# A change to a kernel

A Trainium2 kernel in raw Bass. Each change is traced through the code before it is run; then its result is given, and at the end why.

## The inputs

The reference program's inputs, by name, type and shape:

~~~text
x: float32 [8, 256, 128]
ctx_1024: float32 [8, 256, 128]
g_xattn: float32 [2]
g_ffn: float32 [2]
L0_xattn_Wq: float32 [128, 128]
L0_xattn_Wk: float32 [128, 128]
L0_xattn_Wv: float32 [128, 128]
L0_xattn_lambda_q1: float32 [4]
L0_xattn_lambda_q2: float32 [4]
L0_xattn_lambda_k1: float32 [4]
L0_xattn_lambda_k2: float32 [4]
L0_ffn_gate_w: float32 [128, 8]
L0_ffn_gate_b: float32 [8]
L0_ffn_w1: float32 [8, 128, 512]
L0_ffn_b1: float32 [8, 512]
L0_ffn_w2: float32 [8, 512, 128]
L0_ffn_b2: float32 [8, 128]
L1_xattn_ln_l_w: float32 [128]
L1_xattn_ln_l_b: float32 [128]
L1_xattn_ln_c_w: float32 [128]
L1_xattn_ln_c_b: float32 [128]
L1_xattn_Wq: float32 [128, 1024]
L1_xattn_Wkv: float32 [128, 2048]
L1_xattn_Wo: float32 [1024, 128]
L1_xattn_bo: float32 [128]
L1_ffn_W_lin: float32 [128, 128]
L1_ffn_b_lin: float32 [128]
L1_ffn_gate_w: float32 [8, 128]
L1_ffn_left: float32 [8, 128, 4]
L1_ffn_right: float32 [8, 4, 128]
~~~

## The kernel

This version passes the check below. Parts that the changes do not touch are left out, as marked.

~~~python
from contextlib import ExitStack
from math import exp
import concourse.bass as bass
from concourse import mybir
F32 = mybir.dt.float32
BF16 = mybir.dt.bfloat16
F16 = mybir.dt.float16
F32R = mybir.dt.float32r
ALU = mybir.AluOpType
ACT = mybir.ActivationFunctionType
AX = mybir.AxisListType
P = 128
BATCH, SEQ, DIM = 8, 256, 128
TILES = BATCH * SEQ // P
TPB = SEQ // P
BANK = 512
TPK = BANK // P
CHUNKS = TILES // TPK
EPS = 1e-5
SUBW, HEADS_A, HEADW_A = 4, 16, 8
ROWT, GROUPS = 4, 8
Q_PARTS = (0, 0, 0, 1, 1, 2)
K_PARTS = (0, 1, 2, 0, 1, 0)
PAIRS = len(Q_PARTS)
KROWS = PAIRS * SUBW
MROWS = 2
SLOTS = 3
VPARTS = 3
VCOLS = VPARTS * HEADW_A + 1
LAMBDA_INIT = 0.8
SCALE_A = SUBW ** -0.5
PRING = 8
LAG = 5
A_TILES = ROWT * GROUPS
B_TILES = 2 * GROUPS
QUARTER = 4
HALF = GROUPS // 2
LOADS = 2 * ROWT + 1
COMBINE_LINKS = 7
COMBINE_AT = 8
EXPERTS, CAP, FF = 8, 80, 512
FCH = FF // P
EROWS = EXPERTS * CAP
ECH = EROWS // P
EHALF = EROWS // 2
def lo_on_vector(bt):
    return bt % 4 == 3
LO_V = sum(lo_on_vector(t) for t in range(B_TILES))
LO_G = B_TILES - LO_V
WIDE, HEADS_B, HEADW_B = 1024, 16, 64
PAIRS_B = HEADS_B // 2
SCALE_B = HEADW_B ** -0.5
CLIP = 11.0
RING_B = 4
LAG_B = 2
HEADC_B = HEADW_B + 1
VMID_B, VLOW_B = HEADC_B, HEADC_B + HEADW_B
VCOLS_B = VLOW_B + HEADW_B
AHEAD_B = 2
JOBS_V = 4
V_AT = 2
RING_QK = 4
JOBS_FIRST = [("qk", 0)] + [("v", j) for j in range(JOBS_V)] + [("qk", 1)]
def jobs_with(m, last):
    jobs = [] if last and m + AHEAD_B >= PAIRS_B else [("qk", (m + AHEAD_B) % PAIRS_B, (m + AHEAD_B) // PAIRS_B)]
    if not last and 0 <= m - V_AT < JOBS_V:
        jobs.append(("v", m - V_AT, 1))
    return jobs
JOBS_B = sum(len(jobs_with(m, False)) for m in range(PAIRS_B))
assert JOBS_B % 2 == 0 and len(JOBS_FIRST) % 2 == 0
def job_count(b, m, last=False):
    return b * JOBS_B + (len(JOBS_FIRST) + sum(len(jobs_with(i, last)) for i in range(m)))
def jobs_for_pair(b, m, last=False):
    if m >= AHEAD_B:
        return job_count(b, m - AHEAD_B, last) + 1
    if isinstance(b, int) and b == 0:
        return JOBS_FIRST.index(("qk", m)) + 1
    return job_count(b - 1, PAIRS_B - AHEAD_B + m) + 1
RANK = 4
ER = EXPERTS * RANK
class Chain:
    def __init__(self, eng, sem):
        self.eng, self.sem, self.n, self.base = eng, sem, 0, 0
    def mark(self, ins):
        ins.then_inc(self.sem, 1)
        self.n += 1
    def follow(self):
        self.eng.wait_ge(self.sem, self.base + self.n)
    def link(self, ins):
        self.mark(ins)
        self.follow()
def batches(eng, step, chain=None, links=0):
    step(0, 0, 0, True, False)
    turns = (BATCH - 2) // SLOTS
    with eng.Fori(0, turns) as i:
        if chain:
            start, chain.base = chain.n, i * (SLOTS * links)
        for j in range(1, SLOTS + 1):
            step(i * SLOTS + j, j % SLOTS, i + j // SLOTS, False, False)
    if chain:
        assert chain.n - start == SLOTS * links
        chain.n, chain.base = start + turns * SLOTS * links, 0
    step(BATCH - 1, (BATCH - 1) % SLOTS, (BATCH - 1) // SLOTS, False, True)
def batch_pairs(eng, step, chain=None, links=0):
    step(0, 0, True, False)
    turns = (BATCH - 2) // 2
    with eng.Fori(0, turns) as i:
        if chain:
            start, chain.base = chain.n, i * (2 * links)
        for j in (1, 2):
            step(i * 2 + j, j % 2, False, False)
    if chain:
        assert chain.n - start == 2 * links
        chain.n, chain.base = start + turns * 2 * links, 0
    step(BATCH - 1, (BATCH - 1) % 2, False, True)
def build(nc, I, out):
    with ExitStack() as ctx:
        def sb(name, shape, dt=F32, scope=ctx):
            return scope.enter_context(nc.sbuf_tensor(name, shape, dt))
        def sem(name):
            return ctx.enter_context(nc.semaphore(name))
        ps = ctx.enter_context(nc.psum_tensor("ps", [P, 8, BANK], F32))
        BANK_A, BANK_B, BANK_O, BANK_M = (0, 1), (2, 4), 6, 7
# ... lines 124 to 160 left out
        before = sb("before", [P, P], BF16)
# ... lines 162 to 164 left out
        vp = sb("vp", [P, TILES, HEADS_A, VCOLS], BF16, attn0)
        qaug = [sb(f"qaug{i}", [P, GROUPS, SEQ], BF16, attn0) for i in range(SLOTS)]
        kaug = [sb(f"kaug{i}", [P, GROUPS, ROWT, SEQ], BF16, attn0) for i in range(SLOTS)]
        vbuf = [sb(f"vbuf{i}", [P, TPB, HEADS_A, VCOLS], BF16, attn0) for i in range(SLOTS)]
        nmax = [sb(f"nmax{i}", [P, TPB, ROWT, HALF], F32, attn0) for i in range(2)]
# ... lines 170 to 177 left out
        parts = sb("parts", [P, 2, 3, TILES * P], BF16, early)
        res = sb("res", [P, 2, BANK], F32, early)
        mfill = sb("mfill", [ROWT * MROWS * GROUPS, 2, BANK], BF16, early)
        v32 = sb("v32", [P, TILES, DIM], F32, early)
        vres = xn
# ... lines 183 to 223 left out
        v1 = [sb(f"v1_{i}", [P, TPB, HEADS_B, VCOLS_B], BF16, attn1) for i in range(2)]
        v1res = [sb(f"v1res{i}", [P, BANK], F32, attn1) for i in range(2)]
        pclip = [sb(f"pclip{i}", [P, TPB, 2, SEQ], F32, attn1) for i in range(RING_B)]
        pclo = [sb(f"pclo{i}", [P, TPB, 2, SEQ], F16, attn1) for i in range(RING_B)]
# ... lines 228 to 247 left out
        qk_dram = nc.dram_tensor("qk_dram", [2, ROWT, (KROWS + MROWS) * GROUPS, TILES * P], BF16).ap()
# ... lines 249 to 254 left out
        qk_split = sem("qk_split")
        qk_first, qk_rest = sem("qk_first"), sem("qk_rest")
        fill_ready, slot_clear = sem("fill_ready"), sem("slot_clear")
        v_cast, v_split = sem("v_cast"), sem("v_split")
# ... lines 259 to 297 left out
        JOBS = [("w", 0)] + [(what, c) for c in range(CHUNKS) for what in ("cT", "xT", "q", "k", "v")]
        job_at = {job: n for n, job in enumerate(JOBS)}
        def hi_of(k):
            return pexp[k % PRING][:].bitcast(BF16).rearrange("p r n (t two) -> p r n t two", two=2)[:, :, :, :, 1]
        def clip_hi_of(m):
            return pclip[m % RING_B][:].bitcast(BF16).rearrange("p n r (t two) -> p n r t two", two=2)[:, :, :, :, 1]
        def proj_bank(n):
            return ps[:, (5, 7)[n % 2], :]
        def qk_pieces(n, pair):
            bank, slot = proj_bank(n), pair % RING_QK
            rows = [slice(HEADW_B * r, HEADW_B * (r + 1)) for r in range(2)]
            return [([q[rows[r], r, :] for q in q_parts[slot]], bank[rows[r], 0:SEQ]) for r in range(2)] + \
                   [([k[:] for k in k_parts[slot]], bank[:, SEQ:2 * SEQ])]
        def v_piece(par, j, at):
            t, half = divmod(j, 2)
            return v1[par][:, t, 8 * half:8 * half + 8, at:at + HEADW_B]
        def by_head(bank):
            return bank.rearrange("p (h d) -> p h d", d=HEADW_B)
        def head_bank(k):
            return BANK_B[k % 2]
        @block.sync
        def _(sp):
            tok = lambda ap: ap.rearrange("b (t p) d -> p (b t) d", p=P)
            for c in range(CHUNKS):
                sp.dma_start(x[:, TPK * c:TPK * c + TPK, :], tok(I["x"])[:, TPK * c:TPK * c + TPK, :]).then_inc(ld_x, 16)
            for k, n in enumerate(("Wq", "Wk", "Wv")):
                sp.dma_start(w3[:, k, :], I["L0_xattn_" + n]).then_inc(ld_w, 16)
            sp.dma_start(cx[:], tok(I["ctx_1024"])).then_inc(ld_c, 16)
            for k, n in enumerate(("lambda_q1", "lambda_k1", "lambda_q2", "lambda_k2")):
                sp.dma_start(lam_in[:, k, :], I["L0_xattn_" + n].partition_broadcast(P)).then_inc(ld_small, 16)
            for k, n in enumerate(("g_xattn", "g_ffn")):
                sp.dma_start(gates[:, 2 * k:2 * k + 2], I[n].partition_broadcast(P)).then_inc(ld_small, 16)
            sp.dma_start(gate_w[:], I["L0_ffn_gate_w"]).then_inc(ld_ffn, 16)
            sp.dma_start(gate_b[:], I["L0_ffn_gate_b"].partition_broadcast(P)).then_inc(ld_ffn, 16)
            sp.dma_start(b1_in[:], I["L0_ffn_b1"].rearrange("e (c f) -> (e c) f", f=P)).then_inc(ld_ffn, 16)
            sp.dma_start(b2_in[:], I["L0_ffn_b2"]).then_inc(ld_ffn, 16)
            sp.dma_start(wq1[:], I["L1_xattn_Wq"]).then_inc(ld_l1, 16)
            sp.dma_start(wkv1[:], I["L1_xattn_Wkv"]).then_inc(ld_l1, 16)
            sp.dma_start(wo1[:], I["L1_xattn_Wo"].rearrange("(m p) d -> p m d", p=P)).then_inc(ld_l1, 16)
            for k, n in enumerate(("ln_l_w", "ln_l_b", "ln_c_w", "ln_c_b")):
                sp.dma_start(lnf[:, k:k + 1], I["L1_xattn_" + n].rearrange("(d o) -> d o", o=1)).then_inc(ld_l1, 16)
            sp.dma_start(bo1[:], I["L1_xattn_bo"].partition_broadcast(P)).then_inc(ld_l1, 16)
            sp.dma_start(wl_in[:], I["L1_ffn_W_lin"]).then_inc(ld_f1, 16)
            sp.dma_start(gw_in[:], I["L1_ffn_gate_w"]).then_inc(ld_f1, 16)
            sp.dma_start(gl[:, EXPERTS:].rearrange("p (e r) -> p e r", r=RANK),
                         I["L1_ffn_left"].rearrange("e d r -> d e r")).then_inc(ld_f1, 16)
            sp.dma_start(right_b[0:ER, :], I["L1_ffn_right"].rearrange("e r o -> (e r) o")).then_inc(ld_f1, 16)
            sp.dma_start(right_b[ER:ER + 1, :], I["L1_ffn_b_lin"].rearrange("(a d) -> a d", a=1)).then_inc(ld_f1, 16)
            sp.wait_ge(fill_ready, 1)
            for c in range(CHUNKS):
                for side in range(2):
                    sp.dma_start(qk_dram[side, :, KROWS * GROUPS:, BANK * c:BANK * c + BANK],
                                 mfill[:, side, :]).then_inc(qk_rest if c else qk_first, 16)
            def store_parts(cols, done, stored):
                for side, which in enumerate((Q_PARTS, K_PARTS)):
                    sp.wait_ge(qk_split, 2 * done - 1 + side)
                    for pair, part in enumerate(which):
                        rows = slice(pair * SUBW * GROUPS, (pair + 1) * SUBW * GROUPS)
                        sp.dma_start(qk_dram[side, :, rows, cols], parts[:, side, part, cols]).then_inc(stored, 16)
            store_parts(slice(0, BANK), 1, qk_first)
            sp.wait_ge(qk_first, 16 * 2 * (PAIRS + 1))
            sp.wait_ge(v_split, 1)
            def load_batch(b, s):
                for r in range(ROWT):
                    row = P // ROWT * r
                    for side, dst in enumerate((qaug[s][row:row + KROWS + MROWS, :, :],
                                                kaug[s][row:row + KROWS + MROWS, :, r, :])):
                        sp.dma_start(dst, qk_dram[side, r, :, bass.ds(b * SEQ, SEQ)].rearrange(
                            "(c g) t -> c g t", g=GROUPS)).then_inc(aug_loaded[s], 16)
                sp.dma_start(vbuf[s][:], vp[:, bass.ds(b * TPB, TPB), :, :]).then_inc(aug_loaded[s], 16)
            def m_rows(b, s, half):
                sp.wait_ge(m_copied, b * 2 + half + 1)
                for r in range(ROWT):
                    row = P // ROWT * r + KROWS
                    sp.dma_start(qaug[s][row:row + MROWS, HALF * half:HALF * half + HALF, :],
                                 mT[half][r * MROWS * HALF:(r + 1) * MROWS * HALF, :]).then_inc(m_loaded[s][half], 16)
            assert 2 * SEQ == BANK
            for b in range(2):
                sp.wait_ge(slot_clear, b + 1)
                load_batch(b, b)
            store_parts(slice(BANK, TILES * P), CHUNKS, qk_rest)
            m_rows(0, 0, 0)
            m_rows(0, 0, 1)
            sp.wait_ge(qk_rest, 16 * 2 * (PAIRS + CHUNKS - 1))
            sp.wait_ge(v_split, CHUNKS)
            sp.wait_ge(slot_clear, SLOTS)
            load_batch(2, 2)
            m_rows(1, 1, 0)
            with sp.Fori(0, (BATCH - 2) // SLOTS) as i:
                for j in range(1, SLOTS + 1):
                    b = i * SLOTS + j
                    m_rows(b, j % SLOTS, 1)
                    sp.wait_ge(pv_done, b * B_TILES)
                    load_batch(b + 2 if j < SLOTS else i * 2 + 5, (j + 2) % SLOTS)
                    m_rows(b + 1, (j + 1) % SLOTS, 0)
            m_rows(BATCH - 1, (BATCH - 1) % SLOTS, 1)
            sp.wait_ge(x1_ready, 1)
            sp.dma_start(w1[:], I["L0_ffn_w1"].rearrange("e d f -> d e f")).then_inc(ld_experts, 16)
            sp.dma_start(w2[:], I["L0_ffn_w2"].rearrange("e (c f) d -> f (e c) d", f=P)).then_inc(ld_experts, 16)
            def load_tokens(b, par):
                for side, src in enumerate((latT, cT)):
                    sp.dma_start(tok_b[par][:, side, :].rearrange("p (t n) -> p t n", n=P),
                                 src[:, bass.ds(b * TPB, TPB), :]).then_inc(batch_loaded[par], 16)
            sp.wait_ge(ctxT_out, CHUNKS)
            sp.wait_ge(xT_out, 2 * CHUNKS)
            load_tokens(0, 0)
            load_tokens(1, 1)
            with sp.Fori(0, (BATCH - 2) // 2) as i:
                for j in range(2):
                    sp.wait_ge(tok_split, i * 2 + (j + 1))
                    load_tokens(i * 2 + (j + 2), j)
            for c in range(CHUNKS):
                sp.wait_ge(lin_used, TPK * (c + 1))
                sp.dma_start(tok(out)[:, TPK * c:TPK * c + TPK, :], x[:, TPK * c:TPK * c + TPK, :]).then_inc(out_stored, 16)
            sp.wait_ge(out_stored, 16 * CHUNKS)
        @block.gpsimd
        def _(pool):
            c = Chain(pool, pool_self)
            c.link(nc.gpsimd.memset(ident[:], 0.0))
            c.link(nc.gpsimd.affine_select(out=ident[:], in_=ident[:], compare_op=ALU.not_equal, fill=1.0, base=0,
                                           pattern=[[-1, P]], channel_multiplier=1))
            nc.gpsimd.tensor_copy(identb[:], ident[:]).then_inc(consts_ready, 1)
            c.link(nc.gpsimd.memset(mfill[:, 0, :], 0.0))
            nc.gpsimd.memset(mfill[:, 1, :], 1.0).then_inc(fill_ready, 1)
            for s in range(SLOTS):
                nc.gpsimd.memset(qaug[s][:].bitcast(F32), 0.0)
# ... lines 424 to 443 left out
            nc.gpsimd.affine_select(out=before[:], in_=onesb[:], compare_op=ALU.is_gt, fill=0.0, base=0,
                                    pattern=[[1, P]], channel_multiplier=-1).then_inc(ffn_consts, 1)
            def step(b, s, turn, first, last):
                for k in range(B_TILES):
                    if not lo_on_vector(k):
                        pool.wait_ge(exp_done, b * B_TILES + k + 1)
                        nc.gpsimd.tensor_tensor(plo[k % PRING][:], pexp[k % PRING][:], hi_of(k), ALU.subtract).then_inc(lo_pool, 1)
            batches(pool, step)
# ... lines 452 to 467 left out
            def split_v(b, par, j):
                pool.wait_ge(v1_mid, b * JOBS_V + (j + 1))
                nc.gpsimd.tensor_tensor(v_piece(par, j, VLOW_B), by_head(v1res[j % 2][:]), v_piece(par, j, VMID_B),
                                        ALU.subtract).then_inc(v1_split, 1)
            for j in range(JOBS_V):
                split_v(0, 0, j)
            def step(b, par, first, last):
                for m in range(PAIRS_B):
                    pool.wait_ge(s_clip, b * PAIRS_B + (m + 1))
                    nc.gpsimd.tensor_tensor(pclo[m % RING_B][:], pclip[m % RING_B][:], clip_hi_of(m), ALU.subtract).then_inc(s_low, 1)
                    for what, j, ahead in jobs_with(m, last):
                        if what == "v":
                            split_v(b + ahead, 1 - par, j)
# ... lines 481 to 490 left out
        def _(pe):
            pe.wait_ge(consts_ready, 1)
            for n, (what, c) in enumerate(JOBS):
# ... lines 494 to 500 left out
                elif what in ("xT", "cT"):
                    if what == "xT":
                        pe.wait_ge(xn_ready, c + 1)
                    else:
                        pe.wait_ge(ld_c, 16)
                    src = xn if what == "xT" else cx
                    for t in range(TPK):
                        mm = nc.tensor.transpose(bank[:, P * t:P * t + P], src[:, TPK * c + t, :], ident[:])
                else:
                    need = {"q": ("xT", c), "k": ("cT", c), "v": ("cT", c)}[what]
                    pe.wait_ge(job_out, job_at[need] + 1)
                    if what == "v":
                        for t in range(TPK):
                            mm = nc.tensor.matmul(bank[:, P * t:P * t + P], cT[:, TPK * c + t, :], w3T[:, 2, :],
                                                  start=True, stop=True)
                    else:
                        src = (xT if what == "q" else cT)[:, TPK * c:TPK * c + TPK, :]
                        mm = nc.tensor.matmul(bank, w3T[:, 0 if what == "q" else 1, :], src, start=True, stop=True)
                mm.then_inc(job_full, 1)
            def score_a(b, s, a):
                g, r = a // ROWT, a % ROWT
                if not (isinstance(b, int) and b * A_TILES + a < 2):
                    pe.wait_ge(a_used, b * A_TILES + (a - 1))
                for t in range(TPB):
                    mm = nc.tensor.matmul(ps[:, BANK_A[a % 2], SEQ * t:SEQ * t + SEQ],
                                          qaug[s][:, g, P * t:P * t + P], kaug[s][:, g, r, :],
                                          start=True, stop=True)
                mm.then_inc(a_full, 1)
            def turn_max(b, half):
                pe.wait_ge(m_split, b * 2 + half + 1)
                if not (isinstance(b, int) and b * 2 + half < 1):
                    pe.wait_ge(m_copied, b * 2 + half)
                for t in range(TPB):
                    mm = nc.tensor.transpose(
                        ps[0:ROWT * MROWS * HALF, BANK_M, 0:SEQ // 2].bitcast(BF16)[:, P * t:P * t + P],
                        mpart[half][:, t, :, :, :], identb[:])
                mm.then_inc(m_turned, 1)
            def score_b(b, s, turn, k):
                g = k // 2
                if k == 0:
                    pe.wait_ge(aug_loaded[s], (turn + 1) * (16 * LOADS))
                    pe.wait_ge(m_loaded[s][0], (turn + 1) * (16 * ROWT))
                if k == B_TILES // 2:
                    pe.wait_ge(m_loaded[s][1], (turn + 1) * (16 * ROWT))
                if not (isinstance(b, int) and b * B_TILES + k < 2):
                    pe.wait_ge(exp_done, b * B_TILES + (k - 1))
                for t in range(TPB):
                    for r in range(2):
                        mm = nc.tensor.matmul(ps[:, head_bank(k) + r, SEQ * t:SEQ * t + SEQ],
                                              kaug[s][:, g, 2 * (k % 2) + r, P * t:P * t + P], qaug[s][:, g, :],
                                              start=True, stop=True)
                mm.then_inc(b_full, 1)
            def times_v(b, s, k):
                idx = b * B_TILES
                pe.wait_ge(exp_done, idx + (k + 1))
                g, q = k // 2, k // QUARTER
                dve_lo = sum(lo_on_vector(t) for t in range(k + 1))
                if lo_on_vector(k):
                    pe.wait_ge(lo_dve, b * LO_V + dve_lo)
                else:
                    pe.wait_ge(lo_pool, b * LO_G + (k + 1 - dve_lo))
                if k % QUARTER == 0 and not (isinstance(b, int) and b * 4 + q < 1):
                    pe.wait_ge(o_saved, b * 4 + q)
                for r in range(2):
                    h4 = 2 * (k % 2) + r
                    v = vbuf[s][:, :, (GROUPS * h4 + g) // 2, :]
                    for t in range(TPB):
                        at = ((t * ROWT + h4) * 2 + g % 2) * VCOLS
                        for nt in range(TPB):
                            for lo in range(2):
                                src = plo[k % PRING][:, r, nt, :] if lo else hi_of(k)[:, r, nt, :]
                                mm = nc.tensor.matmul(ps[:, BANK_O, at:at + VCOLS], src[:, P * t:P * t + P],
                                                      v[:, nt, :], start=nt == 0 and lo == 0,
                                                      stop=nt == TPB - 1 and lo == 1)
                mm.then_inc(pv_done, 1)
            def turn_x(src, n):
                for i in range(CHUNKS):
                    pe.wait_ge(xn_ready, CHUNKS * n + i + 1)
                    for t in range(TPK):
                        mm = nc.tensor.transpose(ps[:, i, P * t:P * t + P], src[:, TPK * i + t, :], ident[:])
                    mm.then_inc(xT_full, 1)
            pe.wait_ge(job_out, len(JOBS))
            pe.wait_ge(aug_loaded[0], 16 * LOADS)
            for a in range(A_TILES):
                score_a(0, 0, a)
                if a == A_TILES // 2 + 3:
                    turn_max(0, 0)
            turn_max(0, 1)
            def step(b, s, turn, first, last):
                for k in range(B_TILES):
                    if k == 1 and not first:
                        turn_max(b, 1)
                    score_b(b, s, turn, k)
                    if not last:
                        if k == 0:
                            pe.wait_ge(aug_loaded[(s + 1) % SLOTS], (turn + (s + 1) // SLOTS + 1) * (16 * LOADS))
                        score_a(b + 1, (s + 1) % SLOTS, 2 * k)
                        score_a(b + 1, (s + 1) % SLOTS, 2 * k + 1)
                        if k == B_TILES // 2 + 1:
                            turn_max(b + 1, 0)
                    if k >= LAG:
                        times_v(b, s, k - LAG)
                    elif not first:
                        times_v(b - 1, (s - 1) % SLOTS, B_TILES - LAG + k)
            batches(pe, step)
            for k in range(B_TILES - LAG, B_TILES):
                times_v(BATCH - 1, (BATCH - 1) % SLOTS, k)
            pe.wait_ge(ld_ffn, 16 * 4)
            pe.wait_ge(x1_ready, 1)
            nc.tensor.transpose(ps[:, 4, 0:EXPERTS * FCH], b1_in[:], ident[0:EXPERTS * FCH, 0:EXPERTS * FCH])
            nc.tensor.transpose(ps[:, 4, EXPERTS * FCH:EXPERTS * FCH + EXPERTS], b2_in[:],
                                ident[0:EXPERTS, 0:EXPERTS]).then_inc(bT_full, 1)
            turn_x(xn1, 1)
            pe.wait_ge(xT_out, CHUNKS)
            for t in range(TILES):
                mm = nc.tensor.matmul(ps[:, 5, EXPERTS * t:EXPERTS * t + EXPERTS], xT1[:, t, :], gate_w[:], start=True, stop=True)
            mm.then_inc(logits_full, 1)
            for i in range(CHUNKS):
                pe.wait_ge(xn_ready, CHUNKS * 2 + i + 1)
                for t in range(TPK):
                    mm = nc.tensor.transpose(ps[:, i, P * t:P * t + P], cx[:, TPK * i + t, :], ident[:])
                mm.then_inc(ctxT_full, 1)
            pe.wait_ge(mask_ready, 1)
            pe.wait_ge(ffn_consts, 1)
            nc.tensor.matmul(ps[:, 6, 0:EXPERTS * TILES], before[:], mask[:], start=True, stop=False)
            nc.tensor.matmul(ps[:, 6, 0:EXPERTS * TILES], onesb[:], prior[:], start=False, stop=True).then_inc(rank_full, 1)
            pe.wait_ge(diag_ready, 1)
            pe.wait_ge(ctxT_out, CHUNKS)
            for n in range(CHUNKS):
                nc.tensor.matmul(ps[:, n, :], onesh[:], diag[:, TPK * n:TPK * n + TPK, :], start=True, stop=True).then_inc(row_full, 1)
            pe.wait_ge(xn1_split, 1)
            for t in range(TILES):
                pe.wait_ge(onehot_ready, t + 1)
                if t == 0:
                    pe.wait_ge(bT_out, 1)
                for part in (xn1_high, xn1_low):
                    for half in range(2):
                        mm = nc.tensor.matmul(ps[:, 4 + half, 0:EHALF], part[:, t, :], onehot[t % 4][:, EHALF * half:EHALF * half + EHALF],
                                              start=t == 0 and part is xn1_high, stop=t == TILES - 1 and part is xn1_low)
                mm.then_inc(onehot_used, 1)
            pe.wait_ge(tok_out, 1)
# ... lines 642 to 664 left out
            for t in range(TILES):
                if t >= 4:
                    pe.wait_ge(moe_used, t - 3)
                for j in range(ECH):
                    for part in range(3):
                        mm = nc.tensor.matmul(ps[:, t % 4, 0:DIM], onehotT[:, j, P * t:P * t + P], ypart[:, part, j, :],
                                              start=j == 0 and part == 0, stop=j == ECH - 1 and part == 2)
                mm.then_inc(moe_full, 1)
            turn_x(xn2, 3)
# ... lines 674 to 677 left out
            def project(count, n, what, j, b, par):
                if not (isinstance(count, int) and count < 2):
                    pe.wait_ge(proj_used, count - 1)
                bank = proj_bank(n)
                products = list(enumerate(((0, 0), (0, 1), (1, 0))))
                if what == "qk":
                    for side, w in enumerate((wq_parts, wkv_parts)):
                        for i, (a, c) in products:
                            mm = nc.tensor.matmul(bank[:, SEQ * side:SEQ * side + SEQ], w[a][:, P * j:P * j + P],
                                                  tok_parts[par][c][:, side, :], start=i == 0, stop=i == 2)
                else:
                    t, half = divmod(j, 2)
                    at = WIDE + BANK * half
                    for i, (a, c) in products:
                        mm = nc.tensor.matmul(bank, tok_parts[par][a][:, 1, P * t:P * t + P], wkv_parts[c][:, at:at + BANK],
                                              start=i == 0, stop=i == 2)
                mm.then_inc(proj_full, 1)
            def scores(b, m, last):
                pe.wait_ge(proj_used, jobs_for_pair(b, m, last))
                if not (isinstance(b, int) and b * PAIRS_B + m < 2):
                    pe.wait_ge(s_exp, b * PAIRS_B + (m - 1))
                slot = m % RING_QK
                for t in range(TPB):
                    for i, (a, c) in enumerate(((0, 0), (0, 1), (1, 0))):
                        mm = nc.tensor.matmul(ps[:, 2 * (m % 2) + t, :], k_parts[slot][a][:, P * t:P * t + P],
                                              q_parts[slot][c][:], start=i == 0, stop=i == 2)
                mm.then_inc(s_full, 1)
            def apply_v(b, par, m):
                if m == 0:
                    pe.wait_ge(v1_split, (b + 1) * JOBS_V)
                pe.wait_ge(s_low, b * PAIRS_B + (m + 1))
                if not (isinstance(b, int) and b * PAIRS_B + m < 1):
                    pe.wait_ge(o_norm, b * PAIRS_B + m)
                for t in range(TPB):
# ... lines 712 to 722 left out
            def turn_o(b, par, m):
                pe.wait_ge(o_norm, b * PAIRS_B + (m + 1))
                if not (isinstance(b, int) and b * PAIRS_B + m < 1):
                    pe.wait_ge(oT_out, b * PAIRS_B + m)
                if m == 0 and not (isinstance(b, int) and b == 0):
                    pe.wait_ge(out_used, b)
                for t in range(TPB):
                    mm = nc.tensor.transpose(ps[:, 6, P * t:P * t + P],
                                             on[m % 2][:, t, :, :].rearrange("p r d -> p (r d)"), ident[:])
                mm.then_inc(oT_full, 1)
            def output(b, par):
                pe.wait_ge(oT_out, (b + 1) * PAIRS_B)
                for t in range(TPB):
                    for m in range(PAIRS_B):
                        mm = nc.tensor.matmul(ps[:, 6, P * t:P * t + P], oT[par][:, m, P * t:P * t + P], wo1[:, m, :],
                                              start=m == 0, stop=m == PAIRS_B - 1)
                mm.then_inc(out_full, 1)
# ... lines 740 to 743 left out
            def earlier(do, b, par, m, lag, first):
                if m >= lag:
                    do(b, par, m - lag)
                elif not first:
                    do(b - 1, 1 - par, PAIRS_B - lag + m)
            def step(b, par, first, last):
                n = 0
                for m in range(PAIRS_B):
                    scores(b, m, last)
                    for what, j, ahead in jobs_with(m, last):
                        if what == "v" and j == 0:
                            pe.wait_ge(tok_split, b + 2)
                        project(job_count(b, 0, last) + n, n, what, j, b + ahead, par if ahead == 0 else 1 - par)
                        n += 1
                        if what == "qk":
                            if m == LAG_B + 1 and not first:
                                output(b - 1, 1 - par)
                            earlier(apply_v, b, par, m, LAG_B, first)
# ... lines 762 to 800 left out
        def _(act):
            c = Chain(act, act_self)
            def job(what, n):
                act.wait_ge(job_full, job_at[(what, n)] + 1)
                return ps[:, job_at[(what, n)] % 8, :]
            def root(n, twice=False):
                act.wait_ge(var_ready, n + 1)
                if twice:
                    root_of = nc.scalar.activation(std[:], mv[:, :, 1], ACT.Sqrt, bias=eps[:, 1:2], scale=1 + EPS)
                else:
                    root_of = nc.scalar.activation(std[:], mv[:, :, 1], ACT.Sqrt, bias=eps[:, 0:1])
                root_of.then_inc(std_ready, 1)
            root(0)
            src = job("w", 0)
            for k in range(2):
                nc.scalar.activation(w3T[:, k, :].rearrange("p (r d g) -> p r g d", r=ROWT, g=GROUPS),
                                     src[:, P * k:P * k + P].rearrange("p (r g d) -> p r g d", r=ROWT, g=GROUPS), ACT.Copy)
            nc.scalar.activation(w3T[:, 2, :], src[:, 2 * P:3 * P], ACT.Copy).then_inc(job_out, 1)
            for what, n in JOBS[1:]:
                tiles, cols = slice(TPK * n, TPK * n + TPK), slice(BANK * n, BANK * n + BANK)
                dst = {"xT": xT[:, tiles, :], "cT": cT[:, tiles, :], "v": v32[:, tiles, :],
                       "q": qk32[:, 0, cols], "k": qk32[:, 1, cols]}[what]
# ... lines 823 to 826 left out
            def save_o(b, s, q):
                act.wait_ge(pv_done, b * B_TILES + (q + 1) * QUARTER)
                nc.scalar.activation(oraw[s][:, :, q, :],
                                     ps[:, BANK_O, 0:TPB * ROWT * 2 * VCOLS].rearrange("p (a c) -> p a c", c=2 * VCOLS),
                                     ACT.Copy).then_inc(o_saved, 1)
            def step(b, s, turn, first, last):
                for k in range(B_TILES):
                    act.wait_ge(b_full, b * B_TILES + (k + 1))
                    if not (isinstance(b, int) and b * B_TILES + k < PRING):
                        act.wait_ge(pv_done, b * B_TILES + (k + 1 - PRING))
                    bank = head_bank(k)
                    nc.scalar.activation(pexp[k % PRING][:], ps[:, bank:bank + 2, :].rearrange("p r (n t) -> p r n t", n=TPB),
                                         ACT.Exp, scale=SCALE_A).then_inc(exp_done, 1)
                    if k % QUARTER == 0:
# ... lines 841 to 843 left out
                        elif not first:
                            save_o(b - 1, (s - 1) % SLOTS, q + 4)
            act.wait_ge(qk_first, 16 * 2 * (PAIRS + 1))
            act.wait_ge(qk_rest, 16 * 2 * (PAIRS + CHUNKS - 1))
            act.wait_ge(v_split, CHUNKS)
            batches(act, step)
# ... lines 850 to 866 left out
            for n in range(CHUNKS):
                act.wait_ge(row_full, n + 1)
                nc.scalar.activation(place_row[:, BANK * n:BANK * n + BANK], ps[:, n, :], ACT.Copy).then_inc(row_out, 1)
            act.wait_ge(onehot_used, TILES)
            for half in range(2):
# ... lines 872 to 886 left out
            def split_tokens(b, par):
                act.wait_ge(batch_loaded[par], (b - par) * 16 + 32)
                nc.scalar.activation(tok_parts[par][0][:], tok_b[par][:], ACT.Copy).then_inc(tok_high, 1)
            def copy_proj(count, n, what, j, par):
                act.wait_ge(proj_full, count + 1)
                if what == "qk":
                    for dst, src in qk_pieces(n, j):
                        last = nc.scalar.activation(dst[0], src, ACT.Copy)
                else:
                    last = nc.scalar.activation(v_piece(par, j, 0), by_head(proj_bank(n)), ACT.Copy)
                last.then_inc(proj_high, 1)
            def copy_oT(b, par, m):
                act.wait_ge(oT_full, b * PAIRS_B + (m + 1))
                nc.scalar.activation(oT[par][:, m, :], ps[:, 6, 0:SEQ], ACT.Copy).then_inc(oT_out, 1)
# ... lines 901 to 904 left out
            def step(b, par, first, last):
                n = 0
                for m in range(PAIRS_B):
                    act.wait_ge(s_full, b * PAIRS_B + (m + 1))
                    if not (isinstance(b, int) and b * PAIRS_B + m < RING_B):
                        act.wait_ge(o_full, b * PAIRS_B + (m + 1 - RING_B))
                    nc.scalar.activation(pclip[m % RING_B][:], ps[:, 2 * (m % 2):2 * (m % 2) + 2, :].rearrange("p n (r t) -> p n r t", r=2),
                                         ACT.Exp, scale=SCALE_B).then_inc(s_exp, 1)
                    if m == 1 and not last:
                        split_tokens(b + 1, 1 - par)
                    for what, j, ahead in jobs_with(m, last):
# ... lines 916 to 936 left out
            for n in range(CHUNKS):
                act.wait_ge(twT_full, n + 1)
                nc.scalar.activation(twT[0:ER, BANK * n:BANK * n + BANK], ps[0:ER, n, :], ACT.Copy).then_inc(twT_out, 1)
        @block.vector
        def _(dve):
            c = Chain(dve, dve_self)
            nc.vector.memset(eps[:, 0:1], EPS)
            nc.vector.memset(eps[:, 1:2], EPS * EPS)
            def stats(src, tiles=range(TILES)):
                for t in tiles:
                    last = nc.vector.bn_stats(stat[:, t, :], src[:, t, :])
                return last
            def variances(last):
                c.link(last)
                for t in range(TILES):
                    last = nc.vector.bn_aggr(mv[:, t, :], stat[:, t, :])
                last.then_inc(var_ready, 1)
            def norm(n, src, dst):
                dve.wait_ge(std_ready, n + 1)
                c.link(nc.vector.reciprocal(rstd[:], std[:]))
                for t in range(TILES):
                    last = nc.vector.tensor_scalar(dst[:, t, :], src[:, t, :], mv[:, t, 0:1], rstd[:, t:t + 1], ALU.subtract, ALU.mult)
                    if t % TPK == TPK - 1:
                        last.then_inc(xn_ready, 1)
            dve.wait_ge(ld_x, 16 * CHUNKS)
            variances(stats(x))
            norm(0, x, xn)
            dve.wait_ge(ld_small, 16 * 6)
            c.link(nc.vector.tensor_tensor(lam_pr[:], lam_in[:, 0:4:2, :], lam_in[:, 1:4:2, :], ALU.mult))
            nc.vector.tensor_reduce(lam_s[:], lam_pr[:], AX.X, ALU.add).then_inc(lam_sum, 1)
            for n in range(CHUNKS):
                cols = slice(BANK * n, BANK * n + BANK)
                for side, what in enumerate("qk"):
                    dve.wait_ge(job_out, job_at[(what, n)] + 1)
                    whole, r = qk32[:, side, cols], res[:, side, :]
                    c.link(nc.vector.tensor_copy(parts[:, side, 0, cols], whole))
                    c.link(nc.vector.tensor_tensor(r, whole, parts[:, side, 0, cols], ALU.subtract))
                    c.link(nc.vector.tensor_copy(parts[:, side, 1, cols], r))
                    nc.vector.tensor_tensor(parts[:, side, 2, cols], r, parts[:, side, 1, cols], ALU.subtract).then_inc(qk_split, 1)
            dve.wait_ge(lam_exp, 1)
            c.link(nc.vector.tensor_tensor(lam[:], lam_e[:, 0:1], lam_e[:, 1:2], ALU.subtract))
# ... lines 978 to 980 left out
            def max_a(b, a):
                g, r = a // ROWT, a % ROWT
                dve.wait_ge(a_full, b * A_TILES + (a + 1))
                nc.vector.tensor_reduce(nmax[g // HALF][:, :, r, g % HALF],
                                        ps[:, BANK_A[a % 2], :].rearrange("p (t n) -> p t n", t=TPB),
                                        AX.X, ALU.max, negate=True).then_inc(a_used, 1)
            def split_max(b, half):
                dve.wait_ge(a_used, b * A_TILES + (half + 1) * (A_TILES // 2))
                for t in range(TPB):
                    last = nc.vector.tensor_copy(mpart[half][:, t, :, 0, :], nmax[half][:, t, :, :])
                c.link(last)
                for t in range(TPB):
                    last = nc.vector.tensor_tensor(mpart[half][:, t, :, 1, :], nmax[half][:, t, :, :],
                                                   mpart[half][:, t, :, 0, :], ALU.subtract)
                last.then_inc(m_split, 1)
            def copy_max(b, half):
                dve.wait_ge(m_turned, b * 2 + half + 1)
                nc.vector.tensor_copy(mT[half][:], ps[0:ROWT * MROWS * HALF, BANK_M, 0:SEQ // 2].bitcast(BF16)).then_inc(m_copied, 1)
            def combine(b, s, n):
                raw = oraw[s][:].rearrange("p a q (two c) -> p (a q two) c", two=2)
                part = [raw[:, :, HEADW_A * i:HEADW_A * (i + 1)] for i in range(VPARTS)]
                o = ov[:].rearrange("p a two w -> p (a two) w")
                r = rs[:].rearrange("p a two -> p (a two)")
                xb = x[:, bass.ds(b * TPB, TPB), :].rearrange("p t (h w) -> p (t h) w", w=HEADW_A)
                if n == 0:
                    dve.wait_ge(o_saved, b * 4 + 4)
                c.follow()
                if n == 0:
                    c.mark(nc.vector.tensor_tensor(o, part[1], part[2], ALU.add))
                if n == 1:
                    c.mark(nc.vector.tensor_tensor(o, o, part[0], ALU.add))
                if n == 2:
                    c.mark(nc.vector.reciprocal(r, raw[:, :, VCOLS - 1]))
                if n == 3:
                    c.mark(nc.vector.tensor_tensor(rs[:], rs[:], coef[:].unsqueeze(1).broadcast_to([P, TPB * ROWT * 4, 2]), ALU.mult))
                if n == 4:
                    c.mark(nc.vector.tensor_tensor(o, o, r.unsqueeze(2).broadcast_to([P, TPB * ROWT * 8, HEADW_A]), ALU.mult))
                if n == 5:
                    c.mark(nc.vector.tensor_tensor(ov[:, :, 0, :], ov[:, :, 0, :], ov[:, :, 1, :], ALU.add))
                if n == 6:
                    c.mark(nc.vector.tensor_tensor(xb, xb, ov[:, :, 0, :], ALU.add))
            for a in range(A_TILES):
                max_a(0, a)
                if a == A_TILES // 2 - 1:
                    split_max(0, 0)
                if a == A_TILES - 2:
                    copy_max(0, 0)
            split_max(0, 1)
            copy_max(0, 1)
            def step(b, s, turn, first, last):
                for k in range(B_TILES):
                    if k == 1 and not first:
                        copy_max(b, 1)
                    if not last:
                        max_a(b + 1, 2 * k)
                        max_a(b + 1, 2 * k + 1)
                        if k == B_TILES // 2 - 1:
                            split_max(b + 1, 0)
                        if k == B_TILES // 2 + 2:
                            copy_max(b + 1, 0)
                        if k == B_TILES - 1:
                            split_max(b + 1, 1)
                    if lo_on_vector(k):
                        dve.wait_ge(exp_done, b * B_TILES + (k + 1))
                        nc.vector.tensor_tensor(plo[k % PRING][:], pexp[k % PRING][:], hi_of(k), ALU.subtract).then_inc(lo_dve, 1)
                    if 0 <= k - COMBINE_AT < COMBINE_LINKS and not first:
                        combine(b - 1, (s - 1) % SLOTS, k - COMBINE_AT)
            batches(dve, step, c, COMBINE_LINKS + 2)
            for n in range(COMBINE_LINKS):
                combine(BATCH - 1, (BATCH - 1) % SLOTS, n)
            dve.wait_ge(dve_self, c.n)
            dve.wait_ge(aug_loaded[2], 3 * 16 * LOADS)
            nc.vector.tensor_copy(lam[:], lam[:]).then_inc(x1_ready, 1)
            variances(stats(x))
            norm(1, x, xn1)
            variances(stats(cx))
            norm(2, cx, cx)
            wide = [P, TILES, EXPERTS]
            over_e = lambda ap: ap.unsqueeze(2).broadcast_to(wide)
            dve.wait_ge(logits_full, 1)
            dve.wait_ge(ld_ffn, 16 * 4)
            c.link(nc.vector.tensor_tensor(lg[:], ps[:, 5, 0:TILES * EXPERTS].rearrange("p (t e) -> p t e", e=EXPERTS),
                                           gate_b[:].unsqueeze(1).broadcast_to(wide), ALU.add))
            c.link(nc.vector.tensor_reduce(t16[:], lg[:], AX.X, ALU.max))
            nc.vector.tensor_tensor(lg[:], lg[:], over_e(t16[:]), ALU.subtract).then_inc(logits_max, 1)
            dve.wait_ge(logits_exp, 1)
            c.link(nc.vector.tensor_reduce(t16[:], lg[:], AX.X, ALU.add))
            c.link(nc.vector.reciprocal(t16[:], t16[:]))
            c.link(nc.vector.tensor_tensor(lg[:], lg[:], over_e(t16[:]), ALU.mult))
            c.link(nc.vector.tensor_reduce(gprob[:], lg[:], AX.X, ALU.max))
            c.link(nc.vector.tensor_tensor(ne[:], lg[:], over_e(gprob[:]), ALU.is_lt))
            dve.wait_ge(ffn_consts, 1)
            c.link(nc.vector.scalar_tensor_tensor(ne[:], ne[:], float(EXPERTS), iota_e[:], ALU.mult, ALU.add))
            c.link(nc.vector.tensor_reduce(t16[:], ne[:], AX.X, ALU.min))
            c.link(nc.vector.tensor_tensor(mask[:].rearrange("p e t -> p t e"), iota_e[:], over_e(t16[:]), ALU.is_equal))
            c.link(nc.vector.tensor_tensor_scan(upto[:].rearrange("p e t -> p (e t)"), keep_sum[:].rearrange("p e t -> p (e t)"),
                                                mask[:].rearrange("p e t -> p (e t)"), 0.0, ALU.mult, ALU.add))
            nc.vector.tensor_tensor(prior[:], upto[:], mask[:], ALU.subtract).then_inc(mask_ready, 1)
            dve.wait_ge(rank_full, 1)
            rank = ps[:, 6, 0:EXPERTS * TILES].rearrange("p (e t) -> p e t", e=EXPERTS)
            c.link(nc.vector.tensor_scalar(over[:], rank, float(CAP), float(EROWS), ALU.is_ge, ALU.mult))
            c.link(nc.vector.tensor_tensor(over[:], over[:], rank, ALU.add))
            c.link(nc.vector.tensor_tensor(over[:], over[:], place0[:], ALU.add))
            c.link(nc.vector.tensor_tensor(over[:], over[:], mask[:], ALU.mult))
            c.link(nc.vector.tensor_reduce(place[:], over[:].rearrange("p e t -> p t e"), AX.X, ALU.add))
            nc.vector.tensor_tensor(diag[:], ident[:].unsqueeze(1).broadcast_to([P, TILES, P]),
                                    place[:].unsqueeze(2).broadcast_to([P, TILES, P]), ALU.mult).then_inc(diag_ready, 1)
            for t in range(TILES):
                if t >= 4:
                    dve.wait_ge(onehot_used, t - 3)
                nc.vector.tensor_scalar(onehot[t % 4][:], places[:], place[:, t:t + 1], None, ALU.is_equal).then_inc(onehot_ready, 1)
            dve.wait_ge(row_out, CHUNKS)
            for j in range(ECH):
# ... lines 1094 to 1111 left out
            for t in range(TILES + 1):
# ... lines 1113 to 1115 left out
                if t > 0:
                    dve.wait_ge(moe_used, t)
                    last = nc.vector.bn_stats(stat[:, t - 1, :], x[:, t - 1, :])
            variances(last)
            norm(3, x, xn2)
            low, high = exp(-CLIP), exp(CLIP)
            def split_tokens(b, par):
                dve.wait_ge(tok_high, b + 1)
                nc.vector.tensor_tensor(tok_parts[par][1][:], tok_b[par][:], tok_parts[par][0][:], ALU.subtract).then_inc(tok_split, 1)
            def copy_proj(count, n, what, j, b, par):
                dve.wait_ge(proj_high, count + 1)
                if what == "qk":
# ... lines 1128 to 1130 left out
                    return
                if not (isinstance(b, int) and b * JOBS_V + j < 2):
                    dve.wait_ge(v1_split, b * JOBS_V + (j - 1))
                rest = by_head(v1res[j % 2][:])
# ... lines 1135 to 1137 left out
            def norm_o(b, m):
                dve.wait_ge(o_full, b * PAIRS_B + (m + 1))
                src = ps[:, 4, 0:2 * TPB * HEADC_B].rearrange("p (a c) -> p a c", c=HEADC_B)
                c.link(nc.vector.reciprocal(rsum[m % 2][:], src[:, :, HEADW_B]))
                nc.vector.tensor_tensor(on[m % 2][:].rearrange("p t r d -> p (t r) d"), src[:, :, 0:HEADW_B],
                                        rsum[m % 2][:].unsqueeze(2).broadcast_to([P, 2 * TPB, HEADW_B]),
                                        ALU.mult).then_inc(o_norm, 1)
            def add_output(b):
                dve.wait_ge(out_full, b + 1)
                c.link(nc.vector.tensor_tensor(ysum[:], ps[:, 6, 0:SEQ].rearrange("p (t d) -> p t d", t=TPB),
                                               bo1[:].unsqueeze(1).broadcast_to([P, TPB, DIM]), ALU.add))
                xb = x[:, bass.ds(b * TPB, TPB), :]
                nc.vector.scalar_tensor_tensor(xb, ysum[:], tg[:, 1:2], xb, ALU.mult, ALU.add).then_inc(out_used, 1)
# ... lines 1151 to 1154 left out
            def tail(b, par, m, first):
                if m == LAG_B + 1 and not first:
                    add_output(b - 1)
                if m >= LAG_B:
                    norm_o(b, m - LAG_B)
                elif not first:
                    norm_o(b - 1, PAIRS_B - LAG_B + m)
            def step(b, par, first, last):
                for m in range(PAIRS_B):
                    dve.wait_ge(s_exp, b * PAIRS_B + (m + 1))
                    nc.vector.tensor_scalar(pclip[m % RING_B][:], pclip[m % RING_B][:], low, high, ALU.max, ALU.min).then_inc(s_clip, 1)
                    if m == 1 and not last:
                        split_tokens(b + 1, 1 - par)
                    for i, (what, j, ahead) in enumerate(jobs_with(m, last)):
# ... lines 1169 to 1171 left out
                    if len(jobs_with(m, last)) < 2:
                        tail(b, par, m, first)
                    if last and m > LAG_B + 1:
                        dve.wait_ge(out_used, BATCH - 1)
                        stats(x, range(TILES - TPB)[m - LAG_B - 2::PAIRS_B - LAG_B - 2])
            batch_pairs(dve, step, c, PAIRS_B + 1)
            norm_o(BATCH - 1, PAIRS_B - 2)
            norm_o(BATCH - 1, PAIRS_B - 1)
            add_output(BATCH - 1)
            dve.wait_ge(out_used, BATCH)
            variances(stats(x, range(TILES - TPB, TILES)))
            norm(4, x, xn3)
            dve.wait_ge(lt_full, 1)
# ... lines 1185 to 1215 left out
INPUTS = ['x', 'ctx_1024', 'g_xattn', 'g_ffn', 'L0_xattn_Wq', 'L0_xattn_Wk', 'L0_xattn_Wv', 'L0_xattn_lambda_q1',
# ... lines 1217 to 1220 left out
def kernel(**inputs):
# ... lines 1222 to 1226 left out
    for name in INPUTS:
        a = np.ascontiguousarray(inputs[name])
        arrays["in_" + name] = a
        args[name] = nc.dram_tensor("in_" + name, a.shape, mybir.dt.from_np(a.dtype), kind="ExternalInput").ap()
    out = nc.dram_tensor("out", (BATCH, SEQ, DIM), F32, kind="ExternalOutput").ap()
# ... lines 1232 to 1235 left out
~~~

## The check

Each version is built for the chip and then run in the instruction-level simulator with its race detector on. The run must end, and the outputs must be finite and agree with the reference within bounds. A version can fail by a data race, a semaphore race, a deadlock, NaN or inf, wrong values, a read of memory that it has not written, or a refusal by the build. The simulator fills memory that was never written with NaN and refuses most reads of bytes that still belong to an earlier tile. The race detector takes semaphore waits and drains, with what follows from them, as order. Queue order serves between TensorE's matmuls and transposes, except in the row-tile case below; on another engine it does not order a compute instruction's write after an earlier compute instruction's read, whatever the distance. It also counts as data races, when nothing orders them, two engines on one PSUM bank and 32-partition quadrant, reads included; two matmuls from different row tiles of one tiling mode into one bank and quadrant; and two Pool instructions in which different Q7 cores both read or both write the same 16 partitions, the cores being counted from each operand's start partition. A wait on an engine's compute instruction covers its earlier compute instructions. Most reads of SBUF or PSUM bytes last written under another tensor's name are refused, padding included.

## Change 1, to the kernel above

~~~diff
--- before.py
+++ after.py
@@ -344,10 +344,10 @@
             sp.dma_start(right_b[0:ER, :], I["L1_ffn_right"].rearrange("e r o -> (e r) o")).then_inc(ld_f1, 16)
             sp.dma_start(right_b[ER:ER + 1, :], I["L1_ffn_b_lin"].rearrange("(a d) -> a d", a=1)).then_inc(ld_f1, 16)
             sp.wait_ge(fill_ready, 1)
-            for c in range(CHUNKS):
+            def store_fill(c, stored):
                 for side in range(2):
-                    sp.dma_start(qk_dram[side, :, KROWS * GROUPS:, BANK * c:BANK * c + BANK],
-                                 mfill[:, side, :]).then_inc(qk_rest if c else qk_first, 16)
+                    sp.dma_start(qk_dram[side, :, KROWS * GROUPS:, BANK * c:BANK * c + BANK], mfill[:, side, :]).then_inc(stored, 16)
+            store_fill(0, qk_first)
             def store_parts(cols, done, stored):
                 for side, which in enumerate((Q_PARTS, K_PARTS)):
                     sp.wait_ge(qk_split, 2 * done - 1 + side)
@@ -375,6 +375,8 @@
             for b in range(2):
                 sp.wait_ge(slot_clear, b + 1)
                 load_batch(b, b)
+            for c in range(1, CHUNKS):
+                store_fill(c, qk_rest)
             store_parts(slice(BANK, TILES * P), CHUNKS, qk_rest)
             m_rows(0, 0, 0)
             m_rows(0, 0, 1)
@@ -590,12 +592,15 @@
                 for k in range(B_TILES):
                     if k == 1 and not first:
                         turn_max(b, 1)
-                    score_b(b, s, turn, k)
+                    if k > 0:
+                        score_b(b, s, turn, k)
                     if not last:
                         if k == 0:
                             pe.wait_ge(aug_loaded[(s + 1) % SLOTS], (turn + (s + 1) // SLOTS + 1) * (16 * LOADS))
                         score_a(b + 1, (s + 1) % SLOTS, 2 * k)
                         score_a(b + 1, (s + 1) % SLOTS, 2 * k + 1)
+                    if k == 0:
+                        score_b(b, s, turn, k)
                         if k == B_TILES // 2 + 1:
                             turn_max(b + 1, 0)
                     if k >= LAG:
@@ -1045,13 +1050,18 @@
                         nc.vector.tensor_tensor(plo[k % PRING][:], pexp[k % PRING][:], hi_of(k), ALU.subtract).then_inc(lo_dve, 1)
                     if 0 <= k - COMBINE_AT < COMBINE_LINKS and not first:
                         combine(b - 1, (s - 1) % SLOTS, k - COMBINE_AT)
+                    if last and k < COMBINE_AT:
+                        stats(x, range(TILES - 2 * TPB)[k::COMBINE_AT])
+                    if last and k == B_TILES - 1:
+                        c.follow()
+                        stats(x, range(TILES - 2 * TPB, TILES - TPB))
             batches(dve, step, c, COMBINE_LINKS + 2)
             for n in range(COMBINE_LINKS):
                 combine(BATCH - 1, (BATCH - 1) % SLOTS, n)
             dve.wait_ge(dve_self, c.n)
             dve.wait_ge(aug_loaded[2], 3 * 16 * LOADS)
             nc.vector.tensor_copy(lam[:], lam[:]).then_inc(x1_ready, 1)
-            variances(stats(x))
+            variances(stats(x, range(TILES - TPB, TILES)))
             norm(1, x, xn1)
             variances(stats(cx))
             norm(2, cx, cx)
~~~

### Trace

1. The diff, hunk by hunk.
- Hunk 1 (SP): the `mfill` to `qk_dram` stores become `store_fill(c, stored)`; only chunk 0 (on `qk_first`) is issued at the old place.
- Hunk 2 (SP): chunks 1 to 3 (on `qk_rest`) are issued after `load_batch(0,0)` and `load_batch(1,1)`.
- Hunk 3 (PE `step`): `score_b` for k = 0 moves behind the two `score_a`; a new `if k == 0:` is inserted above the `turn_max(b + 1, 0)` lines. Touches `m_turned`, `m_copied`, `m_split`, `b_full`, `a_full`, `BANK_M`.
- Hunk 4 (DVE): in the last batch, `bn_stats` of `x` into `stat` is done early for tiles 0 to 13; the later `variances` takes stats of tiles 14 and 15 only.

2. Constants. TILES = 8·256/128 = 16, TPB = 2, CHUNKS = 16/4 = 4, A_TILES = 32, B_TILES = 16, PAIRS = 6, so `B_TILES // 2 + 1` = 9 and `B_TILES // 2 + 2` = 10.

3. Hunks 1 and 2: do the counts still agree? `qk_first` gets 2 fill DMAs and 12 part DMAs, 14·16 = 224, and the wait is `16 * 2 * (PAIRS + 1)` = 224. `qk_rest` gets 3·2 = 6 fills and 12 parts, 18·16 = 288, and the wait is `16 * 2 * (PAIRS + CHUNKS - 1)` = 288. Both waits ask for the full total.

4. Does a load read columns whose fill has not landed? Batches 0 and 1 read `qk_dram` columns 0 to 511, which is chunk 0, behind `sp.wait_ge(qk_first, ...)`. The moved fills write columns 512 to 2047, disjoint from those loads. `load_batch(2, 2)` reads columns 512 to 767 after `sp.wait_ge(qk_rest, 288)`. The source `mfill` is covered by `fill_ready`, waited on earlier on the same queue. `mfill` lives in scope `early`; ACT waits for `qk_rest` at 288 before `batches(act, step)`, unchanged, and that total includes the moved fills. These hunks close on those waits.

5. Hunk 3: the indentation. After the change the lines read:
```
if k == 0:
    score_b(b, s, turn, k)
    if k == B_TILES // 2 + 1:
        turn_max(b + 1, 0)
```
The context lines `if k == B_TILES // 2 + 1:` keep their 24-space indent. Before, they belonged to `if not last:` (20 spaces). The inserted `if k == 0:` is also at 20 spaces and comes directly above, so it now owns them. Can k be 0 and 9 at once? No. `turn_max(b + 1, 0)` is never emitted inside `step`.

6. Which `turn_max` calls remain? The prologue issues `turn_max(0, 0)` at a = 19 and `turn_max(0, 1)` after the loop, so `m_turned` reaches 2. In `step`, only `turn_max(b, 1)` at k = 1 with `not first` remains. No other printed line increments `m_turned`, and the passing counts (`b * 2 + half + 1` up to 16 from two calls a batch) leave room for no hidden increment.

7. DVE, batch 0. The prologue's `copy_max(0, 0)` and `copy_max(0, 1)` wait for `m_turned` ≥ 1 and ≥ 2 and bring `m_copied` to 2. In `step` with b = 0: k = 7 does `split_max(1, 0)`, making `m_split` 3. At k = 10, after `max_a(1, 20)` and `max_a(1, 21)` (`a_used` = 32 + 22 = 54), `copy_max(1, 0)` executes `dve.wait_ge(m_turned, b * 2 + half + 1)` = 3. The value is 2. The only increment left is PE's `turn_max(1, 1)` in batch 1, k = 1.

8. Can PE get there? PE batch 0 continues: k = 11 issues `score_a(1, 1, 22)`, which waits `a_used` ≥ 32 + 21 = 53, met. `score_a(1, 1, 23)` waits ≥ 54, met. At k = 12 `score_b(0, 0, 0, 12)` waits `exp_done` ≥ 11, which ACT supplies. Then `score_a(1, 1, 24)` waits `a_used` ≥ 55. Increment 55 comes from `max_a(1, 22)` at DVE k = 11, which stands behind the blocked `copy_max(1, 0)`. PE waits for DVE, and DVE waits for PE.

9. Even past that point, `turn_max(1, 1)` waits `m_split` ≥ 4 (from `split_max(1, 1)` at DVE k = 15) and `m_copied` ≥ 3, both behind the same DVE wait. SP also stops at `m_rows(1, 1, 0)`, waiting `m_copied` ≥ 3. The cycle holds on every schedule.

10. Does the reorder at k = 0 cause a fault before the stall? In batch 0, PE first waits `aug_loaded[1]` ≥ 16·9 = 144, then `score_a(1, 1, 0)` waits `a_used` ≥ 31 and writes bank 0, last read by `max_a(0, 30)`, increment 31. `score_a(1, 1, 1)` waits ≥ 32 for bank 1. Neither depends on `b_full`: DVE's prologue needs only `a_full` and `m_turned` ≤ 2. `score_b(0, 0, 0, 0)` keeps its waits on `aug_loaded[0]` and `m_loaded[0][0]` and writes banks 2 and 3. `b_full` increments still come in order of k. SP reaches `m_rows(0, 0, 0)` after `qk_split` ≥ 8, which DVE produces before attention begins. No race or earlier stall arises here.

11. Does the build object? The `Chain` assertion in `batches` counts links inside the `Fori`, where `last` is False, so the new DVE lines add nothing; `stats` marks no link, and `c.follow()` only waits. The PE `batches` call has no chain. The operands of the new `bn_stats` calls are the same SBUF slices `x[:, t, :]` and `stat[:, t, :]` as in the existing function.

12. Hunk 4, briefly, though it lies in batch 7, beyond the stall. `range(12)[k::8]` for k = 0 to 7 gives {0,8}, {1,9}, {2,10}, {3,11}, {4}, {5}, {6}, {7}: tiles 0 to 11, batches 0 to 5. Batch 5's `x` write (combine n = 6) was at k = 14 of step 6, and the link in `split_max(7, 1)` at k = 15 waits on a later DVE instruction, covering it. Tiles 12 and 13 are written by combine of batch 6 at k = 14 of step 7; `c.follow()` at k = 15 orders the read. Tiles 14 and 15 follow `dve.wait_ge(dve_self, c.n)`. `c.link(last)` in `variances` covers all earlier `bn_stats`. All 16 tiles get stats. The allocation of `stat` is left out, so aliasing with attention buffers is not settled from the printed lines.

13. Weighing. The SP move keeps its totals and its ordering, and the k = 0 reorder keeps its bank guards. The lost `turn_max(b + 1, 0)` gives a wait cycle in batch 0, DVE at `copy_max(1, 0)` on `m_turned` ≥ 3 against PE at `score_a(1, 1, 24)` on `a_used` ≥ 55, certain on every schedule. Any issue with `stat` in hunk 4 would come only in batch 7 and is not reached. The forecast is a deadlock.

Verdict before the run: it deadlocks (chance of passing: 3 in 100).

### Result

The version deadlocked.

~~~text
DeadlockException: Deadlock detected!
simulate(): machine quiescent with 28 timeline(s) still parked — deadlock:
  core 0 I-1400: parked on SemWait { wait: SyncWait { sync_type: semaphore, id: 134, ant_name: Some("a_used"), wait_mode: sem_ge_imm, wait_value: Some(55), wait_reg: None }, receive_overhead_ns: 29 }
  core 0 I-165: parked on SemWait { wait: SyncWait { sync_type: semaphore, id: 143, ant_name: Some("m_copied"), wait_mode: sem_ge_imm, wait_value: Some(3), wait_reg: None }, receive_overhead_ns: 0 }
  core 0 I-540: parked on SemWait { wait: SyncWait { sync_type: semaphore, id: 136, ant_name: Some("exp_done"), wait_mode: sem_ge_imm, wait_value: Some(14), wait_reg: None }, receive_overhead_ns: 35 }
  core 0 I-6820: parked on SemWait { wait: SyncWait { sync_type: semaphore, id: 139, ant_name: Some("pv_done"), wait_mode: sem_ge_imm, wait_value: Some(8), wait_reg: None }, receive_overhead_ns: 8 }
[cut]
~~~

## Trying a fix

Step 5 found it: the inserted `if k == 0:` owns `turn_max(b + 1, 0)`. The message matches steps 8 and 9: `a_used` 55 on PE, `m_copied` 3 on SP; the list is cut. The repair returns the call to `if not last:` and keeps the late `score_b`.

~~~diff
--- before.py
+++ after.py
@@ -600,8 +600,8 @@
                         score_a(b + 1, (s + 1) % SLOTS, 2 * k)
                         score_a(b + 1, (s + 1) % SLOTS, 2 * k + 1)
+                        if k == B_TILES // 2 + 1:
+                            turn_max(b + 1, 0)
                     if k == 0:
                         score_b(b, s, turn, k)
-                        if k == B_TILES // 2 + 1:
-                            turn_max(b + 1, 0)
                     if k >= LAG:
                         times_v(b, s, k - LAG)
~~~

At k = 9 PE again issues `turn_max(b + 1, 0)`, so `m_turned` reaches 3 before `copy_max(1, 0)` at DVE k = 10 needs it. The k = 0 scores of the next batch wait on nothing that `score_b` at k = 0 supplies. The run now reaches the early `bn_stats` in batch 7; `stat` is also used before and after attention, so it is likely not aliased. Left-out buffer scopes remain the main risk, and a small one. Chance of passing: 90 in 100.

The patched version passed the check.

The run confirms that the stall is gone and that the left-out lines raise no second fault under this check; the patched version was not run on a chip. The patch cures the fault and gives up nothing of the change. The moved fills, the late `score_b` at k = 0 and the early `stats` passed only together, so none is proven alone. That `stat` is likely not aliased was a guess at left-out lines.

## Why change 1 failed

The deciding rule comes from the code: indentation decides which `if` owns a line. Before the change, `if not last:` owned the call, so batches 0 to 6 each raised `m_turned` for the first half of the next batch, which `copy_max(b + 1, 0)` awaits. A chip would hang too (not run): the Trainium skill, "Debugging Trainium Hangs", lists unsatisfiable semaphore waits as a usual cause of hangs.

The trace in hindsight. Step 5 decided it by reading the indentation, and steps 8 and 9 named waits that the message prints. One phrase in step 7 is false: "The only increment left". Seven remain, `turn_max(b, 1)` for b = 1 to 7; `turn_max(1, 1)` is only the next, and it is unreachable. Step 6 inferred that no left-out line increments `m_turned`, and the stall agrees. Step 12 left the allocation of `stat` open because its lines are left out. The patched version keeps the early `stats` calls and the moved fills, and the check accepts both.

To carry over. When a new `if` is inserted among existing lines of an engine's loop, check which block the unchanged lines below it now belong to and whether the nested conditions can hold together. Then recount the increments of each semaphore those lines raise against the waits on the other engines.
